# A change to a kernel

A Trainium2 kernel in raw Bass. Each change is traced through the code before it is run; then its result is given, and at the end why.

## The inputs

From the reference program:

~~~python
kernel_name = 'mk_adaln_ffn_d1_seqx_r4_936328'
_drawn_inputs = setup_inputs
def setup_inputs(seed: int=0):
    np.random.seed(seed)
    _w = jnp.asarray
    def _rec_inputs():
        import jax
        import jax.numpy as jnp
        _rk = jax.random.key(seed)
        x = -1.394e-06 + 0.9999 * jax.random.normal(jax.random.fold_in(_rk, 1), (16, 256, 512), jnp.float32)
        _lenS = 256 - jax.random.randint(jax.random.fold_in(_rk, 7), (16,), 0, max(1, 256 // 4) + 1, jnp.int32)
        _lenS2 = 256 - jax.random.randint(jax.random.fold_in(_rk, 8), (16,), 0, max(1, 256 // 4) + 1, jnp.int32)
        cond_2048 = -0.00499425 + 1.0058 * jax.random.normal(jax.random.fold_in(_rk, 11), (16, 512), jnp.float32)
        return (x, cond_2048)
    x, cond_2048 = _rec_inputs()
    def _L0_cond_setup():
        import jax, jax.numpy as jnp
        import numpy as np
        B, T, D = (16, 128, 512)
        key = jax.random.key(seed)
        k0, k1, k2, k3 = jax.random.split(key, 4)
        scale = 1.0 / np.sqrt(D)
        return {'initial_state': jax.random.normal(k0, (B, D), jnp.float32), 'inputs': jax.random.normal(k1, (B, T, D), jnp.float32), 'W_ih': jax.random.normal(k2, (D, 3 * D), jnp.float32) * scale, 'W_hh': jax.random.normal(k3, (D, 3 * D), jnp.float32) * scale, 'b_ih': jnp.zeros((3 * D,), jnp.float32), 'b_hh': jnp.zeros((3 * D,), jnp.float32)}
    _L0_cond_all = _L0_cond_setup()
    _L0_cond_in = {k: v for k, v in _L0_cond_all.items() if k in ('W_ih', 'W_hh', 'b_ih', 'b_hh')}
    del _L0_cond_all
    def _L0_ffn_setup():
        import jax, jax.numpy as jnp
        import numpy as np
        TOP_K = 2
        key = jax.random.key(seed)
        ks = jax.random.split(key, 5)
        B, T, D, E, H = (4, 512, 512, 8, 352)
        s = 1.0 / np.sqrt(D)
        sh = 1.0 / np.sqrt(H)
        return {'x': jax.random.normal(ks[0], (B, T, D), dtype=jnp.float32), 'Wg': jax.random.normal(ks[1], (E, D), dtype=jnp.float32) * s, 'W1': jax.random.normal(ks[2], (E, H, D), dtype=jnp.float32) * s, 'W2': jax.random.normal(ks[3], (E, H, D), dtype=jnp.float32) * s, 'W3': jax.random.normal(ks[4], (E, D, H), dtype=jnp.float32) * sh}
    _L0_ffn_all = _L0_ffn_setup()
    _L0_ffn_in = {k: v for k, v in _L0_ffn_all.items() if k in ('Wg', 'W1', 'W2', 'W3')}
    del _L0_ffn_all
    return {'x': x, 'cond_2048': cond_2048, 'L0_cond_W_ih': _L0_cond_in['W_ih'], 'L0_cond_W_hh': _L0_cond_in['W_hh'], 'L0_cond_b_ih': _L0_cond_in['b_ih'], 'L0_cond_b_hh': _L0_cond_in['b_hh'], 'L0_ffn_Wg': _L0_ffn_in['Wg'], 'L0_ffn_W1': _L0_ffn_in['W1'], 'L0_ffn_W2': _L0_ffn_in['W2'], 'L0_ffn_W3': _L0_ffn_in['W3']}
def setup_inputs(seed=0):
    import zlib
    import numpy as np
    out = dict(_drawn_inputs(seed))
    spreads = {'L0_cond_b_ih': (0.0, 0.1), 'L0_cond_b_hh': (0.0, 0.323)}
    factors = {'cond_2048': 3.616}
    for name, (base, spread) in spreads.items():
        noise = np.random.default_rng([zlib.crc32(name.encode()), seed]).standard_normal(out[name].shape)
        drawn = base * np.exp(spread * noise) if base else spread * noise
        out[name] = jnp.asarray(drawn.astype(out[name].dtype))
    for name, factor in factors.items():
        out[name] = (out[name] * factor).astype(out[name].dtype)
    return out
~~~

## The kernel

This version passes the check below. Lines that stand in the diff are not repeated here, as marked.

~~~python
from contextlib import ExitStack
import concourse.bass as bass
from concourse import mybir
F32 = mybir.dt.float32
F32R = mybir.dt.float32r
F16 = mybir.dt.float16
I32 = mybir.dt.int32
U32 = mybir.dt.uint32
ALU = mybir.AluOpType
ACT = mybir.ActivationFunctionType
AX_X = mybir.AxisListType.X
AX_XY = mybir.AxisListType.XY
RMAX = bass.bass_isa.ReduceOp.max
P = 128
def gru_moe_kernel(nc, x_feat, x_tok, h0_feat, w_hh, b_feat, w_gate, w_units, w_inproj, out):
    CHUNKS, _, K, TOK = x_feat.shape
    B = h0_feat.shape[2]
    D = K * P
# ... lines 19 to 46 stand in the diff
    FFN_OPS = 4
    with ExitStack() as ctx:
        def sb(name, shape, dt=F32):
            return ctx.enter_context(nc.sbuf_tensor(name, shape, dt))
        def ps(name, shape):
            return ctx.enter_context(nc.psum_tensor(name, shape, F32))
        def sem(name):
            return ctx.enter_context(nc.semaphore(name))
        ident = sb("ident", [P, P])
        iota_e = sb("iota_e", [P, E])
        zeros_r = sb("zeros_r", [P, P], F32R)
        whh = sb("whh", [P, 2, K, M * P], F16)
        bias = sb("bias", [P, 2, M])
        gi_bias = sb("gi_bias", [P, M])
        bhn = sb("bhn", [P, K, B])
        wg_raw = sb("wg_raw", [P, K, E])
        wg = sb("wg", [P, K, P], F32R)
        mags = sb("mags", [P, 8])
        spare = sb("spare", [P, 1])
        sc = sb("sc", [P, 8])
        h_now = sb("h_now", [P, 2, K, B])
        h_parts = sb("h_parts", [P, K, 2, B], F16)
        h_log = sb("h_log", [P, K, TOK])
        rz1 = sb("rz1", [P, 2 * K, B])
        rz = sb("rz", [P, 2 * K, B])
        rzs = sb("rzs", [P, 2 * K, B])
        hn1 = sb("hn1", [P, K, B])
        hn = sb("hn", [P, K, B])
        rh = sb("rh", [P, K, B])
        npre = sb("npre", [P, K, B])
        nt = sb("nt", [P, K, B])
        zh = sb("zh", [P, K, B])
        omz = sb("omz", [P, K, B])
        nmix = sb("nmix", [P, K, B])
        x_raw = sb("x_raw", [P, K, TOK])
        x_split = sb("x_split", [P, 2, K, TOK], F32R)
        wi_split = sb("wi_split", [P, 2, UCOLS], F32R)
        gi = sb("gi", [P, 2, M, TOK])
# ... lines 85 to 91 stand in the diff
        hid_split = sb("hid_split", [P, 2, 2, TOK], F32R)
        scT = sb("scT", [2 * E, TOK])
        score = sb("score", [P, TT, E])
        score1 = sb("score1", [P, TT, E])
        top = sb("top", [P, TT, 8])
        top_i = sb("top_i", [P, TT, 8], U32)
        top_f = sb("top_f", [P, TT, 8])
        gap = sb("gap", [P, TT])
        prob = sb("prob", [P, 2, TT])
        w_1 = sb("w_1", [P, TT, E])
        w_2 = sb("w_2", [P, TT, E])
        w_te = sb("w_te", [P, TT, E])
        wT = sb("wT", [E, TOK])
        w_exp = sb("w_exp", [P, 2, TOK])
        y_sb = sb("y_sb", [P, TT, D])
        w_dram = nc.dram_tensor("w_scratch", [E, TOK], F32, kind="Internal").ap()
        y_ps = ps("y_ps", [P, TT, 512])
        a_ps = ps("a_ps", [P, 512])
# ... lines 110 to 115 stand in the diff
        mag_ready = sem("mag_ready")
        gh_ready = sem("gh_ready")
        gru_ops = sem("gru_ops")
        sig_rz = sem("sig_rz")
        tanh_n = sem("tanh_n")
# ... lines 121 to 132 stand in the diff
        a_mm = sem("a_mm")
        b_mm = sem("b_mm")
        sig_a = sem("sig_a")
        ffn_ops = sem("ffn_ops")
        hid_hi = sem("hid_hi")
        f_hi = sem("f_hi")
        f_lo = sem("f_lo")
        score_mm = sem("score_mm")
        route_ops = sem("route_ops")
        score_T = sem("score_T")
        probs = sem("probs")
        w_T = sem("w_T")
        wT_out = sem("wT_out")
        w_loaded = [sem("w_even_loaded"), sem("w_odd_loaded")]
        y_read = sem("y_read")
        xres_loaded = sem("xres_loaded")
        stored = sem("stored")
# ... lines 150 to 165 stand in the diff
                group(CHUNKS - 1, g, True, False, True)
            finish(CHUNKS - 1)
            start(CHUNKS, False, True)
            with eng.Fori(0, GROUPS) as g:
                group(CHUNKS, g, False, False, True)
            finish(CHUNKS)
        def step_no(c, g, s):
# ... lines 173 to 183 stand in the diff
                eng.wait_ge(const_ready, 2)
            else:
                nc.vector.memset(spare[:], 0.0)
        block = ctx.enter_context(nc.Block())
        @block.sync
        def _(sp):
            sp.dma_start(whh_raw[:], w_hh).then_inc(loaded, 16)
# ... lines 191 to 226 stand in the diff
            pool.wait_ge(const_ready, 1)
            nc.gpsimd.affine_select(out=ident[:], in_=ident[:], compare_op=ALU.not_equal, fill=1.0,
                                    base=0, pattern=[[-1, P]], channel_multiplier=1
                                    ).then_inc(const_ready, 1)
            pool.wait_ge(const_ready, 2)
            pool.wait_ge(setup, 3)
            nc.gpsimd.partition_all_reduce(mags[:, 4:5], mags[:, 2:3], P, RMAX).then_inc(mag_ready, 1)
            nc.gpsimd.partition_all_reduce(mags[:, 5:6], mags[:, 3:4], P, RMAX).then_inc(mag_ready, 1)
            for f in range(CHUNKS):
                if f:
                    pool.wait_ge(stored, 16 * f)
                pool.dma_start(y_sb[:], x_tok[bass.ds(f * TOK, TOK), :].rearrange(
                    "(t p) d -> p t d", p=P)).then_inc(xres_loaded, 16)
                pool.wait_ge(route_ops, N_ROUTE * (f + 1))
                if f:
                    for e in range(2):
                        pool.wait_ge(w_loaded[e], 16 * (E // 2) * f)
# ... lines 244 to 306 stand in the diff
                            nc.scalar.activation(sig[:], a_ps[:], ACT.Sigmoid, scale=scale(SC_IH)
                                                 ).then_inc(sig_a, 1)
                            if i + 1 < UG:
                                split_wu(c, g, i + 1)
# ... lines 311 to 321 stand in the diff
            def chain(ins):
                done[0] += 1
                ins.then_inc(setup, 1)
# ... lines 325 to 330 stand in the diff
            chain(V.tensor_scalar(mags[:, 3:4], mags[:, 3:4], 1.0, None, ALU.max))
            dve.wait_ge(mag_ready, 2)
            chain(V.tensor_scalar(mags[:, 4:6], mags[:, 4:6], 2.0 ** -40, None, ALU.max))
            chain(V.tensor_scalar(sc[:, SC_PW:SC_PH + 1].bitcast(I32), mags[:, 4:6].bitcast(I32),
                                  0x7F800000, None, ALU.bitwise_and))
            chain(V.tensor_scalar(sc[:, SC_W:SC_H + 1].bitcast(I32), sc[:, SC_PW:SC_PH + 1].bitcast(I32),
                                  -1.0, float((127 + 14 + 127) << 23), ALU.mult, ALU.add))
            chain(V.tensor_scalar(sc[:, SC_IH:SC_IH + 1], scale(SC_PH), 2.0 ** -14, None, ALU.mult))
            chain(V.tensor_scalar(sc[:, SC_INV:SC_INV + 1], scale(SC_PW), 2.0 ** -14, scale(SC_IH),
                                  ALU.mult, ALU.mult))
            chain(V.tensor_scalar(sc[:, SC_NH:SC_NH + 1], scale(SC_H), -1.0, None, ALU.mult))
            chain(V.tensor_scalar(whh[:, 0], whh_raw[:], scale(SC_W), None, ALU.mult))
            chain(V.scalar_tensor_tensor(out=whh[:, 1], in0=whh_raw[:], scalar=scale(SC_W),
                                         in1=whh[:, 0], op0=ALU.mult, op1=ALU.subtract))
            chain(V.tensor_scalar(h_now[:, 0], h_now[:, 1], scale(SC_H), None, ALU.mult))
            chain(V.tensor_copy(h_parts[:, :, 0], h_now[:, 0]))
            chain(V.tensor_tensor(h_parts[:, :, 1], h_now[:, 0], h_parts[:, :, 0], ALU.subtract))
            chain(V.tensor_copy(gi_bias[:], bias[:, 0]))
            chain(V.tensor_tensor(gi_bias[:, 0:2 * K], bias[:, 0, 0:2 * K], bias[:, 1, 0:2 * K], ALU.add))
            chain(V.tensor_copy(bhn[:], bias[:, 1, 2 * K:M].unsqueeze(2).to_broadcast([P, K, B])))
            chain(V.memset(zeros_r[:].bitcast(F32), 0.0))
            for k in range(K):
                V.tensor_copy(wg[:, k], zeros_r[:].bitcast(F32))
            for e in range(E):
                chain(V.memset(iota_e[:, e:e + 1], float(e)))
# ... lines 356 to 375 stand in the diff
                    ins.then_inc(route_ops, 1)
                    n[0] += 1
# ... lines 378 to 386 stand in the diff
                settle(nc.vector)
                for t in range(TT):
                    op(V.max(top[:, t], score[:, t]), t == TT - 1)
                settle(nc.vector)
                for t in range(TT):
# ... lines 392 to 397 stand in the diff
                                       ALU.is_equal, ALU.mult), False)
                for t in range(TT):
                    op(V.tensor_scalar(w_2[:, t], iota_e[:], top_f[:, t, 1:2], prob[:, 1, t:t + 1],
                                       ALU.is_equal, ALU.mult), t == TT - 1)
# ... lines 402 to 419 stand in the diff
                at = g * (GS * B) + s * B
# ... lines 421 to 431 stand in the diff
                after(RZ_A)
                op(V.scalar_tensor_tensor(out=rz[:], in0=gh_ps[:, 0:2 * K, 1, :], scalar=inv,
                                          in1=rz1[:], op0=ALU.mult, op1=ALU.add))
                op(V.scalar_tensor_tensor(out=hn1[:], in0=gh_ps[:, 2 * K:M, 0, :], scalar=inv,
                                          in1=bhn[:], op0=ALU.mult, op1=ALU.add))
                after(HN_A)
                op(V.scalar_tensor_tensor(out=hn[:], in0=gh_ps[:, 2 * K:M, 1, :], scalar=inv,
                                          in1=hn1[:], op0=ALU.mult, op1=ALU.add))
                after(HN_B)
                dve.wait_ge(sig_rz, t + 1)
                op(V.tensor_tensor(rh[:], rzs[:, 0:K], hn[:], ALU.mult))
                after(R_HN)
                op(V.tensor_tensor(npre[:], rh[:], gi_c[:, 2 * K:M], ALU.add))
                op(V.tensor_tensor(zh[:], rzs[:, K:2 * K], h_now[:, now], ALU.mult))
                op(V.tensor_scalar(omz[:], rzs[:, K:2 * K], scale(SC_NH), scale(SC_H), ALU.mult, ALU.add))
                after(ONE_Z)
                dve.wait_ge(tanh_n, t + 1)
                op(V.tensor_tensor(nmix[:], nt[:], omz[:], ALU.mult))
                after(N_MIX)
                op(V.tensor_tensor(h_now[:, new], nmix[:], zh[:], ALU.add))
                after(H_NEW)
                op(V.tensor_copy(h_parts[:, :, 0], h_now[:, new]))
                after(H_HI)
# ... lines 455 to 490 stand in the diff
                                            ).then_inc(ffn_ops, 1)
            def finish(c):
                f = c - 1
                dve.wait_ge(wu_used, SPLITS + UNITS * (f + 1))
# ... lines 495 to 509 stand in the diff
                            mm = pe.matmul(gh_ps[:, m].rearrange("p a b -> p (a b)"),
                                           whh[:, part, k, m * P:(m + 1) * P],
# ... lines 512 to 535 stand in the diff
                        mm = pe.matmul(dst[:], wu_split[:, u % SPLITS, a, col + k * P:col + (k + 1) * P],
                                       f_split[:, b, k], start=(i == 0 and k == 0),
                                       stop=(i == 2 and k == K - 1))
                mm.then_inc(signal, 1)
            def down(c, g, u):
                n = unit_no(c, g, u)
                pe.wait_ge(ffn_ops, FFN_OPS * (n + 1) + HID_LO)
                for t in range(TT):
                    for a, b in PARTS:
                        mm = pe.matmul(y_ps[:, t], hid_split[:, u % 2, a, t * P:(t + 1) * P],
# ... lines 546 to 591 stand in the diff
    import concourse.bacc as bacc
    from concourse import mybir as mb
    from concourse.bass_utils import run_bass_kernel_spmd
    x = np.asarray(x)
# ... lines 596 to 620 stand in the diff
        "x_feat": x_feat,
        "x_tok": x_tok,
        "h0_feat": feat(np.asarray(cond_2048).T),
        "w_hh": feat(np.asarray(L0_cond_W_hh)),
        "b_feat": b_feat,
        "w_gate": feat(np.asarray(L0_ffn_Wg).T),
# ... lines 627 to 633 stand in the diff
    gru_moe_kernel(nc, *args, y)
    r = run_bass_kernel_spmd(nc, [{f"in_{n}": a for n, a in arrays.items()}], core_ids=[0])
    return np.ascontiguousarray(r.results[0]["out_y"].reshape(T, B, D).transpose(1, 0, 2))
~~~

## The check

Each version is built for the chip and then run in the instruction-level simulator with its race detector on. The run must end, and the outputs must be finite and agree with the reference within bounds. A version can fail by a data race, a semaphore race, a deadlock, NaN or inf, wrong values, a read of memory that it has not written, or a refusal by the build. The simulator fills memory that was never written with NaN and refuses most reads of bytes that still belong to an earlier tile. The race detector takes semaphore waits and drains, with what follows from them, as order. Queue order serves between TensorE's matmuls and transposes, except in the row-tile case below; on another engine it does not order a compute instruction's write after an earlier compute instruction's read, whatever the distance. It also counts as data races, when nothing orders them, two engines on one PSUM bank and 32-partition quadrant, reads included; two matmuls from different row tiles of one tiling mode into one bank and quadrant; and two Pool instructions in which different Q7 cores both read or both write the same 16 partitions, the cores being counted from each operand's start partition. A wait on an engine's compute instruction covers its earlier compute instructions. Most reads of SBUF or PSUM bytes last written under another tensor's name are refused, padding included.

## Change 1, to the kernel above

~~~diff
--- before.py
+++ after.py
@@ -19,28 +19,35 @@
     M = 3 * K
     E = w_gate.shape[2]
     UNITS = w_units.shape[0]
-    PER_E = UNITS // E
-    GROUPS = w_inproj.shape[0]
+    GROUPS = 2
     STEPS = TOK // B
     GS = STEPS // GROUPS
     UG = UNITS // GROUPS
-    MG = M // GROUPS
+    EG = E // GROUPS
+    HE = UNITS * P // E
+    WI = w_inproj.shape[0]
+    MW = M // WI
+    assert WI == 2 + GROUPS and UG * P == EG * HE
     TT = TOK // P
     W1, W2, W3 = 0, K * P, 2 * K * P
     UCOLS = 3 * K * P
     SPLITS = 3
-    assert UG % SPLITS == 0 and UG % 2 == 0 and MG * K * P == UCOLS
-    BLOCKS = [
-        [("A", 0), ("B", 0), ("G", 0)],
-        [("A", 1), ("B", 1), ("Y", 0)],
-        [("A", 2), ("B", 2)],
-        [("Y", 1), ("A", 3), ("B", 3)],
-        [("G", 1), ("Y", 2), ("A", 4)],
-        [("B", 4), ("Y", 3)],
-        [("A", 5), ("B", 5), ("Y", 4)],
-        [("G", 2), ("Y", 5)],
-    ]
-    assert GS == len(BLOCKS)
+    assert MW * K * P == UCOLS and UG % 2 == 1 and EG % 2 == 0
+    order = []
+    for u in range(UG):
+        order += [("A", u), ("B", u)] + [("Y", u - 1)] * (u > 0)
+        order += [("G", (u - 3) // 3)] * (u in (3, 6))
+    order += [("G", MW - 1), ("Y", UG - 1)]
+    BLOCKS = [order[len(order) * s // GS:len(order) * (s + 1) // GS] for s in range(GS)]
+    def experts_of(u):
+        rows = []
+        for e in range(u * P // HE, ((u + 1) * P - 1) // HE + 1):
+            r0, r1 = max(0, e * HE - u * P), min(P, (e + 1) * HE - u * P)
+            if r0 == 32 and r1 > 64:
+                rows.append((e, r0, 64))
+                r0 = 64
+            rows.append((e, r0, r1))
+        return rows
     (RZ_A, RZ_B, HN_A, HN_B, R_HN, N_PRE, Z_H, ONE_Z, N_MIX, H_NEW, H_HI, H_LO, H_LOG) = range(1, 14)
     GRU_OPS = 13
     (SILU, GATED, WEIGHTED, HID_LO) = range(1, 5)
@@ -85,7 +92,7 @@
         assert M * TOK == K * M * P
         whh_raw = gi[:, 1].rearrange("p a b -> p (a b)").rearrange("p (k m) -> p k m", k=K)
         f_split = sb("f_split", [P, 2, K, TOK], F32R)
-        w_raw = sb("w_raw", [P, UCOLS])
+        w_raw = sb("w_raw", [P, 2, UCOLS])
         wu_split = sb("wu_split", [P, SPLITS, 2, UCOLS], F32R)
         sig = sb("sig", [P, TOK])
         hid = sb("hid", [P, TOK])
@@ -110,6 +117,7 @@
         b_ps = ps("b_ps", [P, 512])
         gh_ps = ps("gh_ps", [P, M, 2, B])
         misc_ps = ps("misc_ps", [P, 512])
+        GI_BANKS = (misc_ps, b_ps, misc_ps)
         loaded = sem("loaded")
         const_ready = sem("const_ready")
         setup = sem("setup")
@@ -121,12 +129,12 @@
         x_loaded = sem("x_loaded")
         x_hi = sem("x_hi")
         x_lo = sem("x_lo")
-        wi_loaded = sem("wi_loaded")
+        wi_loaded = [sem("wi_loaded_0"), sem("wi_loaded_1")]
         wi_hi = sem("wi_hi")
         wi_lo = sem("wi_lo")
         gi_mm = sem("gi_mm")
         gi_ready = sem("gi_ready")
-        wu_loaded = sem("wu_loaded")
+        wu_loaded = [sem("wu_loaded_0"), sem("wu_loaded_1")]
         wu_hi = sem("wu_hi")
         wu_lo = sem("wu_lo")
         wu_used = sem("wu_used")
@@ -150,16 +158,21 @@
         SC_W, SC_H, SC_INV, SC_IH, SC_NH, SC_PW, SC_PH = range(7)
         def scale(i):
             return sc[:, i:i + 1]
-        def walk(eng, start, group, finish):
+        def walk(eng, prep, start, group, finish):
+            prep(0, False)
+            start(-1, True, False)
             with eng.Fori(0, GROUPS) as g:
                 group(-1, g, False, True, False)
+            prep(1, False)
             start(0, True, False)
             with eng.Fori(0, GROUPS) as g:
                 group(0, g, True, True, False)
+            prep(2, False)
             with eng.Fori(1, CHUNKS - 1) as c:
                 start(c, True, True)
                 with eng.Fori(0, GROUPS) as g:
                     group(c, g, True, True, True)
+                prep(c + 2, True)
                 finish(c)
             start(CHUNKS - 1, False, True)
             with eng.Fori(0, GROUPS) as g:
@@ -173,11 +186,15 @@
             return c * STEPS + g * GS + s
         def unit_no(c, g, u):
             return (c - 1) * UNITS + g * UG + u
-        def piece_no(c, g, j):
-            return (c + 1) * M + g * MG + j
-        def group_no(c, g):
-            return (c + 1) * GROUPS + g
+        def wi_no(c, p):
+            return (c + 1) * WI + p
+        def gate_no(c, p, j):
+            return (c + 1) * M + p * MW + j
+        CREDIT = 1
+        def prev_in_ring(n, u):
+            return n - SPLITS if u >= SPLITS else n - u - (UG - u) % SPLITS - ((UG - u) % SPLITS == 0) * SPLITS
         N_ROUTE = 6 + 2 * TT + 3 * TT
+        GAP = 5 + 2 * TT
         N_SETUP = 20 + E
         def settle(eng):
             if eng is nc.sync:
@@ -191,36 +208,40 @@
             sp.dma_start(h_now[:, 1], h0_feat).then_inc(loaded, 16)
             sp.dma_start(bias[:], b_feat).then_inc(loaded, 16)
             sp.dma_start(wg_raw[:], w_gate).then_inc(loaded, 16)
-            def load_x(n):
+            def prep(n, ffn):
                 settle(nc.sync)
-                sp.wait_ge(x_lo, n)
-                sp.dma_start(x_raw[:], x_feat[bass.ds(n, 1)].rearrange("o p k t -> (o p) k t")
+                sp.wait_ge(x_lo, n + CREDIT)
+                sp.dma_start(x_raw[:], x_feat[bass.ds(n % CHUNKS, 1)].rearrange("o p k t -> (o p) k t")
                              ).then_inc(x_loaded, 16)
+                load_wi(wi_no(n - 1, 0), 0, 0, wi_no(n - 1, 0), (n - 2) * UNITS - 1 if ffn else None)
+            def load_wi(w, row, slot, wi_split_no, units):
+                settle(nc.sync)
+                sp.wait_ge(wi_lo, wi_split_no + CREDIT)
+                if units is not None:
+                    settle(nc.sync)
+                    sp.wait_ge(wu_lo, units + 1 + CREDIT)
+                sp.dma_start(w_raw[:, slot], w_inproj[bass.ds(row, 1)].rearrange("o p n -> (o p) n")
+                             ).then_inc(wi_loaded[slot], 16)
             def start(c, proj, ffn):
                 if proj:
-                    load_x(c + 1)
+                    load_wi(wi_no(c, 1), 1, 1, wi_no(c, 0), unit_no(c, 0, 0) if ffn else None)
             def group(c, g, rec, proj, ffn):
                 if proj:
-                    settle(nc.sync)
-                    sp.wait_ge(wi_lo, group_no(c, g))
-                    if ffn:
-                        settle(nc.sync)
-                        sp.wait_ge(wu_lo, unit_no(c, g, 0))
-                    sp.dma_start(w_raw[:], w_inproj[bass.ds(g, 1)].rearrange("o p n -> (o p) n")
-                                 ).then_inc(wi_loaded, 16)
+                    load_wi(wi_no(c, 2 + g), 2 + g, 0, wi_no(c, 1 + 2 * g), unit_no(c, g, 0) - 1 if ffn else None)
                 if ffn:
                     for u in range(UG):
                         n = unit_no(c, g, u)
                         settle(nc.sync)
-                        sp.wait_ge(wu_lo, n)
-                        if proj and u == 0:
+                        sp.wait_ge(wu_lo, n + (u == 0) + CREDIT)
+                        if proj and u < 2:
                             settle(nc.sync)
-                            sp.wait_ge(wi_lo, group_no(c, g) + 1)
-                        sp.dma_start(w_raw[:],
+                            sp.wait_ge(wi_lo, wi_no(c, 2 + g) + u + CREDIT)
+                        elif not proj and u == 1:
+                            sp.wait_ge(wi_lo, CHUNKS * WI + 1 + CREDIT)
+                        sp.dma_start(w_raw[:, (u + 1) % 2],
                                      w_units[bass.ds(g * UG + u, 1)].rearrange("o p n -> (o p) n")
-                                     ).then_inc(wu_loaded, 16)
-            load_x(0)
-            walk(sp, start, group, lambda c: None)
+                                     ).then_inc(wu_loaded[(u + 1) % 2], 16)
+            walk(sp, prep, start, group, lambda c: None)
         @block.gpsimd
         def _(pool):
             nc.gpsimd.memset(ident[:], 0.0).then_inc(const_ready, 1)
@@ -244,63 +265,69 @@
                 pool.dma_start(w_dram, wT[:]).then_inc(wT_out, 16)
                 pool.wait_ge(wT_out, 16 * (f + 1))
                 for e in range(E):
-                    n = f * UNITS + (e - 1) * PER_E
-                    if e == 0:
-                        pool.wait_ge(ffn_ops, FFN_OPS * (f * UNITS + 1))
-                    if e > 1:
-                        pool.wait_ge(ffn_ops, FFN_OPS * (n + 1))
+                    last = UNITS * f - 1 if e < 2 else UNITS * f + ((e - 1) * HE - 1) // P
+                    pool.wait_ge(ffn_ops, FFN_OPS * (last + 1) + WEIGHTED)
                     pool.dma_start(w_exp[:, e % 2], w_dram[e:e + 1, :].to_broadcast([P, TOK])
                                    ).then_inc(w_loaded[e % 2], 16)
-                pool.wait_ge(y_read, TT * (f + 1))
+                pool.wait_ge(y_read, TT * (f + 1) + CREDIT)
                 pool.dma_start(out[bass.ds(f * TOK, TOK), :].rearrange("(t p) d -> p t d", p=P),
                                y_sb[:]).then_inc(stored, 16)
             pool.wait_ge(stored, 16 * CHUNKS)
         @block.scalar
         def _(act):
+            def prep(n, ffn):
+                act.wait_ge(x_loaded, 16 * (n + 1))
+                act.wait_ge(gi_mm, M * n + CREDIT)
+                nc.scalar.copy(x_split[:, 0], x_raw[:]).then_inc(x_hi, 1)
+                split_wi(n - 1, 0, 0)
+            def split_wi(c, p, slot):
+                there = c + 2 if slot else (c + 1) * (WI - 1) + (p - 1 if not isinstance(p, int) or p else 0) + 1
+                act.wait_ge(wi_loaded[slot], 16 * there)
+                act.wait_ge(gi_mm, gate_no(c, p, 0) + CREDIT)
+                nc.scalar.copy(wi_split[:, 0], w_raw[:, slot]).then_inc(wi_hi, 1)
+            def split_wu(c, g, u):
+                n = unit_no(c, g, u)
+                there = ((c - 1) * GROUPS + g) * ((UG + (u + 1) % 2) // 2) + u // 2 + 1
+                act.wait_ge(wu_loaded[(u + 1) % 2], 16 * there)
+                act.wait_ge(wu_used, prev_in_ring(n, u) + 1 + SPLITS)
+                nc.scalar.copy(wu_split[:, u % SPLITS, 0], w_raw[:, (u + 1) % 2]).then_inc(wu_hi, 1)
+            def take_gi(c, p, j, src):
+                act.wait_ge(gi_mm, gate_no(c, p, j) + 1 + CREDIT)
+                m = p * MW + j
+                nc.scalar.activation(gi[:, bass.ds((c + 1) % 2, 1), bass.ds(m, 1), :], src[:], ACT.Identity,
+                                     bias=gi_bias[:, bass.ds(m, 1)]).then_inc(gi_ready, 1)
             def start(c, proj, ffn):
-                if proj:
-                    split_x(c + 1)
                 if ffn:
                     f = c - 1
-                    act.wait_ge(gru_ops, GRU_OPS * STEPS * c)
-                    act.wait_ge(b_mm, UNITS * f)
+                    act.wait_ge(gru_ops, GRU_OPS * STEPS * c + CREDIT)
+                    act.wait_ge(b_mm, UNITS * f + CREDIT)
                     nc.scalar.copy(f_split[:, 0], h_log[:]).then_inc(f_hi, 1)
-                    act.wait_ge(route_ops, (N_ROUTE) * f + N_ROUTE - 3 * TT - 1)
+                if proj:
+                    for j in range(MW):
+                        take_gi(c, 0, j, GI_BANKS[j])
+                    split_wi(c, 1, 1)
+                if ffn:
+                    act.wait_ge(route_ops, N_ROUTE * f + GAP)
                     nc.scalar.activation(prob[:, 0], gap[:], ACT.Sigmoid).then_inc(probs, 1)
                     nc.scalar.activation(prob[:, 1], gap[:], ACT.Sigmoid, scale=-1.0).then_inc(probs, 1)
-            def split_x(n):
-                act.wait_ge(x_loaded, 16 * (n + 1))
-                act.wait_ge(gi_mm, M * n)
-                nc.scalar.copy(x_split[:, 0], x_raw[:]).then_inc(x_hi, 1)
-            def split_wi(c, g):
-                act.wait_ge(wi_loaded, 16 * (group_no(c, g) + 1))
-                act.wait_ge(gi_mm, piece_no(c, g, 0))
-                nc.scalar.copy(wi_split[:, 0], w_raw[:]).then_inc(wi_hi, 1)
-            def split_wu(c, g, u):
-                n = unit_no(c, g, u)
-                act.wait_ge(wu_loaded, 16 * (n + 1))
-                act.wait_ge(wu_used, n + 1)
-                nc.scalar.copy(wu_split[:, u % SPLITS, 0], w_raw[:]).then_inc(wu_hi, 1)
+                if proj:
+                    for j in range(MW):
+                        take_gi(c, 1, j, GI_BANKS[j])
             def group(c, g, rec, proj, ffn):
-                if proj:
-                    split_wi(c, g)
                 if ffn:
                     split_wu(c, g, 0)
+                if proj:
+                    split_wi(c, 2 + g, 0)
                 for s in range(GS):
                     if rec:
                         t = step_no(c, g, s)
-                        act.wait_ge(gru_ops, GRU_OPS * t + RZ_B)
+                        act.wait_ge(gru_ops, GRU_OPS * t + RZ_B + CREDIT)
                         nc.scalar.activation(rzs[:], rz[:], ACT.Sigmoid).then_inc(sig_rz, 1)
-                        act.wait_ge(gru_ops, GRU_OPS * t + N_PRE)
+                        act.wait_ge(gru_ops, GRU_OPS * t + N_PRE + CREDIT)
                         nc.scalar.activation(nt[:], npre[:], ACT.Tanh).then_inc(tanh_n, 1)
                     for kind, i in BLOCKS[s]:
                         if kind == "G" and proj:
-                            n = piece_no(c, g, i)
-                            act.wait_ge(gi_mm, n + 1)
-                            nc.scalar.activation(gi[:, bass.ds((c + 1) % 2, 1), bass.ds(g * MG + i, 1), :],
-                                                 misc_ps[:], ACT.Identity,
-                                                 bias=gi_bias[:, bass.ds(g * MG + i, 1)]
-                                                 ).then_inc(gi_ready, 1)
+                            take_gi(c, 2 + g, i, misc_ps)
                         if kind == "A" and ffn:
                             n = unit_no(c, g, i)
                             act.wait_ge(a_mm, n + 1)
@@ -311,11 +338,11 @@
                         if kind == "B" and ffn:
                             n = unit_no(c, g, i)
                             act.wait_ge(ffn_ops, FFN_OPS * (n + 1) + WEIGHTED)
-                            act.wait_ge(wu_used, n + 2)
+                            act.wait_ge(wu_used, n + SPLITS - (1 if i else 0))
                             nc.scalar.copy(hid_split[:, i % 2, 0], hid[:]).then_inc(hid_hi, 1)
+            act.sem_inc(gi_ready, CREDIT)
             act.wait_ge(setup, N_SETUP)
-            split_x(0)
-            walk(act, start, group, lambda c: None)
+            walk(act, prep, start, group, lambda c: None)
         @block.vector
         def _(dve):
             done = [0]
@@ -325,6 +352,9 @@
                 dve.wait_ge(setup, done[0])
             V = nc.vector
             dve.sem_inc(ffn_ops, FFN_OPS)
+            dve.sem_inc(wu_lo, 1 + CREDIT)
+            for credited in (x_lo, wi_lo, gru_ops, y_read):
+                dve.sem_inc(credited, CREDIT)
             dve.wait_ge(loaded, 64)
             chain(V.tensor_reduce(mags[:, 2:3], whh_raw[:], AX_XY, ALU.max, apply_absolute_value=True))
             chain(V.tensor_reduce(mags[:, 3:4], h_now[:, 1], AX_XY, ALU.max, apply_absolute_value=True))
@@ -356,20 +386,22 @@
             chain(V.tensor_copy(wg[:, :, 0:E], wg_raw[:]))
             chain(V.tensor_tensor(wg[:, :, E:2 * E], wg_raw[:], wg[:, :, 0:E].bitcast(F32), ALU.subtract))
             assert done[0] == N_SETUP, done[0]
-            def split_x(n):
+            def prep(n, ffn):
                 dve.wait_ge(x_hi, n + 1)
                 V.tensor_tensor(x_split[:, 1], x_raw[:], x_split[:, 0].bitcast(F32), ALU.subtract
                                 ).then_inc(x_lo, 1)
-            def split_wi(c, g):
-                dve.wait_ge(wi_hi, group_no(c, g) + 1)
-                V.tensor_tensor(wi_split[:, 1], w_raw[:], wi_split[:, 0].bitcast(F32), ALU.subtract
+                split_wi(n - 1, 0, 0)
+            def split_wi(c, p, slot):
+                dve.wait_ge(wi_hi, wi_no(c, p) + 1)
+                V.tensor_tensor(wi_split[:, 1], w_raw[:, slot], wi_split[:, 0].bitcast(F32), ALU.subtract
                                 ).then_inc(wi_lo, 1)
             def split_wu(c, g, u):
                 dve.wait_ge(wu_hi, unit_no(c, g, u) + 1)
-                V.tensor_tensor(wu_split[:, u % SPLITS, 1], w_raw[:],
+                V.tensor_tensor(wu_split[:, u % SPLITS, 1], w_raw[:, (u + 1) % 2],
                                 wu_split[:, u % SPLITS, 0].bitcast(F32), ALU.subtract
                                 ).then_inc(wu_lo, 1)
-            def route(f):
+            def route(c, proj):
+                f = c - 1
                 base = N_ROUTE * f
                 n = [0]
                 def op(ins, wait=True):
@@ -378,9 +410,11 @@
                     if wait:
                         dve.wait_ge(route_ops, base + n[0])
                 dve.wait_ge(score_mm, f + 1)
-                op(V.tensor_copy(scT[:], misc_ps[0:2 * E, :]), False)
+                op(V.tensor_copy(scT[:], a_ps[0:2 * E, :]), False)
+                if proj:
+                    split_wi(c, 1, 1)
                 dve.wait_ge(score_T, f + 1)
-                halves = misc_ps[:, 0:TT * 2 * E].rearrange("p (t e) -> p t e", t=TT)
+                halves = b_ps[:, 0:TT * 2 * E].rearrange("p (t e) -> p t e", t=TT)
                 op(V.tensor_scalar(score1[:], halves[:, :, 0:E], scale(SC_IH), None, ALU.mult))
                 op(V.scalar_tensor_tensor(out=score[:], in0=halves[:, :, E:2 * E], scalar=scale(SC_IH),
                                           in1=score1[:], op0=ALU.mult, op1=ALU.add))
@@ -392,6 +426,7 @@
                     op(V.max_index(top_i[:, t], top[:, t], score[:, t]), t == TT - 1)
                 op(V.tensor_copy(top_f[:], top_i[:]))
                 op(V.tensor_tensor(gap[:], top[:, :, 0], top[:, :, 1], ALU.subtract))
+                assert n[0] == GAP
                 dve.wait_ge(probs, 2 * (f + 1))
                 for t in range(TT):
                     op(V.tensor_scalar(w_1[:, t], iota_e[:], top_f[:, t, 0:1], prob[:, 0, t:t + 1],
@@ -402,18 +437,17 @@
                 for t in range(TT):
                     op(V.tensor_tensor(w_te[:, t], w_1[:, t], w_2[:, t], ALU.add), False)
                 dve.wait_ge(w_T, f + 1)
-                dve.wait_ge(wT_out, 16 * f)
-                op(V.tensor_copy(wT[:], misc_ps[0:E, :]), False)
+                dve.wait_ge(xres_loaded, 16 * c)
+                op(V.tensor_copy(wT[:], a_ps[0:E, :]), False)
                 assert n[0] == N_ROUTE, n[0]
             def start(c, proj, ffn):
-                if proj:
-                    split_x(c + 1)
-                if ffn:
-                    f = c - 1
-                    dve.wait_ge(f_hi, f + 1)
+                if ffn:
+                    dve.wait_ge(f_hi, c)
                     V.tensor_tensor(f_split[:, 1], h_log[:], f_split[:, 0].bitcast(F32), ALU.subtract
                                     ).then_inc(f_lo, 1)
-                    route(f)
+                    route(c, proj)
+                elif proj:
+                    split_wi(c, 1, 1)
             def gru_step(c, g, s):
                 t = step_no(c, g, s)
                 now, new = s % 2, (s + 1) % 2
@@ -421,11 +455,11 @@
                 gi_c = gi[:, bass.ds(c % 2, 1), :, bass.ds(at, B)].rearrange("p o m b -> p (o m) b")
                 inv = scale(SC_INV)
                 def after(k):
-                    dve.wait_ge(gru_ops, GRU_OPS * t + k)
+                    dve.wait_ge(gru_ops, GRU_OPS * t + k + CREDIT)
                 def op(ins):
                     ins.then_inc(gru_ops, 1)
                 if s == 0:
-                    dve.wait_ge(gi_ready, M * (c + 1))
+                    dve.wait_ge(gi_ready, M * (c + 1) + CREDIT)
                 dve.wait_ge(gh_ready, t + 1)
                 op(V.scalar_tensor_tensor(out=rz1[:], in0=gh_ps[:, 0:2 * K, 0, :], scalar=inv,
                                           in1=gi_c[:, 0:2 * K], op0=ALU.mult, op1=ALU.add))
@@ -455,36 +489,37 @@
                 op(V.tensor_tensor(h_parts[:, :, 1], h_now[:, new], h_parts[:, :, 0], ALU.subtract))
                 op(V.tensor_copy(h_log[:, :, bass.ds(at, B)], h_now[:, new]))
             def group(c, g, rec, proj, ffn):
-                if proj:
-                    split_wi(c, g)
                 if ffn:
                     split_wu(c, g, 0)
+                if proj:
+                    split_wi(c, 2 + g, 0)
                 for s in range(GS):
                     if rec:
                         gru_step(c, g, s)
                     for kind, i in BLOCKS[s] if ffn else []:
                         n = unit_no(c, g, i)
+                        at = FFN_OPS * (n + 1)
                         if kind == "A":
                             dve.wait_ge(sig_a, n + 1)
-                            dve.wait_ge(ffn_ops, FFN_OPS * (n + 1))
+                            dve.wait_ge(ffn_ops, at)
                             V.scalar_tensor_tensor(out=hid[:], in0=a_ps[:], scalar=scale(SC_IH),
                                                    in1=sig[:], op0=ALU.mult, op1=ALU.mult
                                                    ).then_inc(ffn_ops, 1)
-                            if i + 1 < UG:
-                                split_wu(c, g, i + 1)
                         if kind == "B":
-                            at = FFN_OPS * (n + 1)
-                            dve.wait_ge(b_mm, n + 1)
+                            dve.wait_ge(b_mm, n + 1 + CREDIT)
                             dve.wait_ge(ffn_ops, at + SILU)
                             V.scalar_tensor_tensor(out=hid[:], in0=b_ps[:], scalar=scale(SC_IH),
                                                    in1=hid[:], op0=ALU.mult, op1=ALU.mult
                                                    ).then_inc(ffn_ops, 1)
-                            e = i // PER_E
-                            if i % PER_E == 0:
-                                dve.wait_ge(w_loaded[e], 16 * ((c - 1) * (E // 2) + g + 1))
-                            dve.wait_ge(ffn_ops, at + GATED)
-                            V.tensor_tensor(hid[:], hid[:], w_exp[:, e],
-                                            ALU.mult).then_inc(ffn_ops, 1)
+                            for e, r0, r1 in experts_of(i):
+                                if e * HE >= i * P:
+                                    dve.wait_ge(w_loaded[e % 2], 16 * ((c - 1) * (E // 2) + g * (EG // 2) + e // 2 + 1))
+                                if r0 == 0:
+                                    dve.wait_ge(ffn_ops, at + GATED)
+                                ins = V.tensor_tensor(hid[r0:r1], hid[r0:r1], w_exp[r0:r1, e % 2], ALU.mult)
+                            ins.then_inc(ffn_ops, 1)
+                            if i + 1 < UG:
+                                split_wu(c, g, i + 1)
                             dve.wait_ge(hid_hi, n + 1)
                             V.tensor_tensor(hid_split[:, i % 2, 1], hid[:],
                                             hid_split[:, i % 2, 0].bitcast(F32), ALU.subtract
@@ -495,15 +530,16 @@
                 dve.wait_ge(xres_loaded, 16 * (f + 1))
                 for t in range(TT):
                     V.tensor_tensor(y_sb[:, t], y_ps[:, t], y_sb[:, t], ALU.add).then_inc(y_read, 1)
-            split_x(0)
-            walk(dve, start, group, finish)
+            walk(dve, prep, start, group, finish)
         @block.tensor
         def _(pe):
             PARTS = ((0, 0), (0, 1), (1, 0))
             pe.sem_inc(wu_used, SPLITS)
+            for credited in (gi_mm, b_mm):
+                pe.sem_inc(credited, CREDIT)
             def recur(c, g, s):
                 t = step_no(c, g, s)
-                pe.wait_ge(gru_ops, GRU_OPS * t)
+                pe.wait_ge(gru_ops, GRU_OPS * t + CREDIT)
                 for m in range(M):
                     for k in range(K):
                         for part in range(2):
@@ -512,24 +548,27 @@
                                            h_parts[:, k].rearrange("p a b -> p (a b)"),
                                            start=(k == 0 and part == 0), stop=(k == K - 1 and part == 1))
                 mm.then_inc(gh_ready, 1)
-            def project(c, g, j):
-                n = piece_no(c, g, j)
+            def project(c, p, j, dst, before):
                 if j == 0:
-                    pe.wait_ge(x_lo, c + 2)
-                    pe.wait_ge(wi_lo, group_no(c, g) + 1)
-                pe.wait_ge(gi_ready, n)
+                    pe.wait_ge(x_lo, c + 2 + CREDIT)
+                    pe.wait_ge(wi_lo, wi_no(c, p) + 1 + CREDIT)
+                pe.wait_ge(gi_ready, gate_no(c, p, j) + 1 - before + CREDIT)
                 for i, (a, b) in enumerate(PARTS):
                     for k in range(K):
-                        mm = pe.matmul(misc_ps[:], wi_split[:, a, (j * K + k) * P:(j * K + k + 1) * P],
+                        mm = pe.matmul(dst[:], wi_split[:, a, (j * K + k) * P:(j * K + k + 1) * P],
                                        x_split[:, b, k], start=(i == 0 and k == 0),
                                        stop=(i == 2 and k == K - 1))
                 mm.then_inc(gi_mm, 1)
-            def up(c, g, u, dst, col, signal):
+            def up(c, g, u, dst, col, signal, proj):
                 n = unit_no(c, g, u)
                 if signal is a_mm:
-                    pe.wait_ge(wu_lo, n + 1)
+                    if u == 0:
+                        pe.wait_ge(route_ops, N_ROUTE * c)
+                    pe.wait_ge(wu_lo, n + 2 + CREDIT)
                     pe.wait_ge(ffn_ops, FFN_OPS * n + SILU)
                 else:
+                    if u == 0 and proj:
+                        pe.wait_ge(gi_ready, gate_no(c, 1, 2) + CREDIT)
                     pe.wait_ge(ffn_ops, FFN_OPS * n + GATED)
                 for i, (a, b) in enumerate(PARTS):
                     for k in range(K):
@@ -546,46 +585,66 @@
                                        wu_split[:, u % SPLITS, b, W3:W3 + D],
                                        start=False, stop=True, skip_group_check=True)
                 mm.then_inc(wu_used, 1)
-            def start(c, proj, ffn):
-                if not ffn:
-                    return
-                f = c - 1
-                pe.wait_ge(y_read, TT * f)
-                for t in range(TT):
-                    pe.matmul(y_ps[:, t], zeros_r[:], wg[:].rearrange("p k n -> p (k n)"), start=True, stop=True,
-                              skip_group_check=True)
+            def scores(f):
                 pe.wait_ge(f_lo, f + 1)
-                pe.wait_ge(gi_ready, M * (c + 1) if not isinstance(c, int) or c < CHUNKS else M * CHUNKS)
+                pe.wait_ge(ffn_ops, FFN_OPS * (UNITS * f + 1))
                 for b in range(2):
                     for k in range(K):
-                        mm = pe.matmul(misc_ps[:], wg[:, k], f_split[:, b, k],
+                        mm = pe.matmul(a_ps[:], wg[:, k], f_split[:, b, k],
                                        start=(b == 0 and k == 0), stop=(b == 1 and k == K - 1))
                 mm.then_inc(score_mm, 1)
                 pe.wait_ge(route_ops, N_ROUTE * f + 1)
                 for t in range(TT):
-                    mm = pe.matmul(misc_ps[:, t * 2 * E:(t + 1) * 2 * E], scT[:, t * P:(t + 1) * P],
-                                      ident[0:2 * E, 0:2 * E])
+                    mm = pe.matmul(b_ps[:, t * 2 * E:(t + 1) * 2 * E], scT[:, t * P:(t + 1) * P],
+                                   ident[0:2 * E, 0:2 * E])
                 mm.then_inc(score_T, 1)
+            def clear_y(f):
+                pe.wait_ge(y_read, TT * f + CREDIT)
+                for t in range(TT):
+                    pe.matmul(y_ps[:, t], zeros_r[:], wg[:].rearrange("p k n -> p (k n)"), start=True, stop=True,
+                              skip_group_check=True)
+            def weights_T(f):
                 pe.wait_ge(route_ops, N_ROUTE * (f + 1) - 1)
                 for t in range(TT):
-                    mm = pe.matmul(misc_ps[0:E, t * P:(t + 1) * P], w_te[:, t], ident[:])
+                    mm = pe.matmul(a_ps[0:E, t * P:(t + 1) * P], w_te[:, t], ident[:])
                 mm.then_inc(w_T, 1)
+            def start(c, proj, ffn):
+                if proj:
+                    project(c, 0, 0, GI_BANKS[0], 1)
+                    if ffn:
+                        pe.wait_ge(ffn_ops, FFN_OPS * (UNITS * (c - 1) + 1))
+                    project(c, 0, 1, GI_BANKS[1], 2)
+                    project(c, 0, 2, GI_BANKS[2], 2)
+                if ffn:
+                    if proj:
+                        pe.wait_ge(gi_ready, gate_no(c, 0, 2) + CREDIT)
+                    scores(c - 1)
+                    clear_y(c - 1)
+                if proj:
+                    project(c, 1, 0, GI_BANKS[0], 1)
+                    if ffn:
+                        pe.wait_ge(route_ops, N_ROUTE * (c - 1) + 4)
+                    project(c, 1, 1, GI_BANKS[1], 2)
+                if ffn:
+                    weights_T(c - 1)
+                if proj:
+                    project(c, 1, 2, GI_BANKS[2], 2)
             def group(c, g, rec, proj, ffn):
                 for s in range(GS):
                     if rec:
                         recur(c, g, s)
                     for kind, i in BLOCKS[s]:
                         if kind == "G" and proj:
-                            project(c, g, i)
+                            project(c, 2 + g, i, misc_ps, 1)
                         elif kind == "A" and ffn:
-                            up(c, g, i, a_ps, W1, a_mm)
+                            up(c, g, i, a_ps, W1, a_mm, proj)
                         elif kind == "B" and ffn:
-                            up(c, g, i, b_ps, W2, b_mm)
+                            up(c, g, i, b_ps, W2, b_mm, proj)
                         elif kind == "Y" and ffn:
                             down(c, g, i)
             pe.wait_ge(setup, N_SETUP)
             pe.wait_ge(const_ready, 2)
-            walk(pe, start, group, lambda c: None)
+            walk(pe, lambda n, ffn: None, start, group, lambda c: None)
 def kernel(x, cond_2048, L0_cond_W_ih, L0_cond_W_hh, L0_cond_b_ih, L0_cond_b_hh,
            L0_ffn_Wg, L0_ffn_W1, L0_ffn_W2, L0_ffn_W3):
     import numpy as np
@@ -596,25 +655,20 @@
     B, T, D = x.shape
     K, M = D // P, 3 * D // P
     E, H, _ = np.asarray(L0_ffn_W1).shape
-    STEPS, GROUPS = 32, 4
+    STEPS, WI = 32, 4
     CHUNKS, TOK = T // STEPS, STEPS * B
-    HP = -(-H // P)
     x_tok = np.ascontiguousarray(x.transpose(1, 0, 2)).reshape(T * B, D)
     x_feat = np.ascontiguousarray(x_tok.reshape(CHUNKS, TOK, K, P).transpose(0, 3, 2, 1))
     def feat(w):
         return np.ascontiguousarray(w.reshape(K, P, -1).transpose(1, 0, 2))
-    def padded(w):
-        out = np.zeros((E, HP * P, D), w.dtype)
-        out[:, :H] = w
-        return out.reshape(E * HP, P, D)
-    w1, w2 = padded(np.asarray(L0_ffn_W1)), padded(np.asarray(L0_ffn_W2))
-    w3 = padded(np.asarray(L0_ffn_W3).transpose(0, 2, 1))
+    w1, w2 = np.asarray(L0_ffn_W1).reshape(E * H, D), np.asarray(L0_ffn_W2).reshape(E * H, D)
+    w3 = np.asarray(L0_ffn_W3).transpose(0, 2, 1).reshape(-1, P, D)
     def up_unit(w):
         return w.reshape(-1, P, K, P).transpose(0, 3, 2, 1).reshape(-1, P, K * P)
     w_units = np.ascontiguousarray(np.concatenate([up_unit(w1), up_unit(w2), w3], axis=2))
     w_ih = np.asarray(L0_cond_W_ih)
     w_inproj = np.ascontiguousarray(
-        w_ih.reshape(K, P, GROUPS, M // GROUPS, P).transpose(2, 1, 3, 0, 4)).reshape(GROUPS, P, -1)
+        w_ih.reshape(K, P, WI, M // WI, P).transpose(2, 1, 3, 0, 4)).reshape(WI, P, -1)
     b_feat = np.ascontiguousarray(
         np.stack([np.asarray(L0_cond_b_ih), np.asarray(L0_cond_b_hh)]).reshape(2, M, P).transpose(2, 0, 1))
     arrays = {
@@ -627,7 +681,7 @@
         "w_units": w_units,
         "w_inproj": w_inproj,
     }
-    nc = bacc.Bacc("TRN2", target_bir_lowering=False, num_devices=1, dynamic_dma_scratch_size=8192)
+    nc = bacc.Bacc("TRN2", target_bir_lowering=False, num_devices=1, dynamic_dma_scratch_size=4096)
     args = [nc.dram_tensor(f"in_{n}", a.shape, mb.dt.from_np(a.dtype), kind="ExternalInput").ap()
             for n, a in arrays.items()]
     y = nc.dram_tensor("out_y", (T * B, D), mb.dt.float32, kind="ExternalOutput").ap()
~~~

### Trace

1. Hunks in order.
- Constants: GROUPS=2, WI=4, MW=3; `BLOCKS` is generated and `experts_of` added.
- `w_raw` gets two slots.
- `GI_BANKS` = misc, b, misc.
- `wi_loaded` and `wu_loaded` become one semaphore per slot.
- `walk` gains `prep`.
- Numbering helpers, CREDIT and GAP.
- SP loads; Pool's `w_exp` waits; ACT splits and `take_gi`.
- DVE credits, splits, route banks, the `wT` wait and WEIGHTED by rows.
- PE `project`, `scores`, `clear_y`, `weights_T`.
- Host packing without padding; DMA scratch 8192 to 4096.

2. Shapes. K=4, M=12, E=8, CHUNKS=8, TOK=512. UNITS=8*352/128=22, UG=11, EG=4, HE=352. Asserts: 11*128=4*352; 3*4*128=1536; 11 odd, 4 even. `order` has 22+10+2+2=36 entries over 16 blocks. Host arrays reshape to 22 units and 4 `w_inproj` rows, with columns (j*K+k)*P as `project` reads them. The shapes agree.

3. Space, in bytes per partition. ident through sc 28276; h_now, h_parts, h_log to 37236; gate temporaries to 40820; x_raw 49012; x_split 65396; wi_split 77684; gi 126836; f_split 143220; w_raw 155508; wu_split 192372; sig and hid 196468; hid_split 204660; routing tiles and wT to 209828; w_exp 213924; y_sb 222116. With 4096 scratch the total is 226212, against 229376 (224 KiB in the Trainium skill's SBUF page). About 3 KiB is left, enough for small padding. A 128-partition, 4-row Pool DMA is 512 runs, about 32 per engine; the smaller ring should hold that. PSUM is unchanged at 4+1+1+1+1 banks.

4. Is a `w_raw` slot overwritten early? `wu_lo` starts at 2, so value v means v-2 splits. Unit u uses slot (u+1)%2. `sp.wait_ge(wu_lo, n + (u == 0) + CREDIT)` gives n-1 splits for u>0, so unit n-2 is done; for u=0 it gives n, so the prior u=10 (slot 1) is done. Projection p=2+g into slot 0 needs X-1 splits, X being the group's first unit: u=9 is finished. `prep(c+2)` needs 22c-1 splits, again u=9. Row 1 into slot 1 needs all 22(c-1). Conversely, u=0 waits for p=1's split, and u=1 for p=2+g's. For c=7, `CHUNKS * WI + 1 + CREDIT`=34: 32 normal splits, one from `prep(8)`, one credit, so it is reachable and guards slot 0. `x_feat` index 8%8=0 stays in bounds. Every reuse has its wait.

5. Load counts. Slot 0 takes p=0,2,3, so `there`=(c+1)*3+1,2,3; slot 1 takes c+2. Units: slot 1 six per group, slot 0 five, matching `(UG + (u + 1) % 2) // 2`. Each next load waits for the previous split, so two transfers never share a semaphore in flight.

6. Ring of `wu_split` with UG=11. `prev_in_ring` gives base-2 for u=0 (u=9), base-1 for u=1 (u=10), base-3 for u=2 (u=8). All have the same u%3. `wu_used` starts at 3 and the wait is prev+4, so that `down` is finished. ACT reaches split(i+1) in block A i; PE has issued Y(i-2) by then, so no cycle. `hid_split`: u=10 and the next u=0 share slot 0; the wait n+3 for i=0 means down n-1 is done, and n+2 otherwise means n-2 is done. The odd count is handled.

7. PSUM in `start`, c=1. Piece (0,0) to misc with all pieces taken. Before piece (0,1) to b_ps, `ffn_ops` ≥ 4*(22(c-1)+1) closes old GATED reads. Piece (0,2) to misc waits for gi_ready g0+2, that is, one credit plus pieces through (0,0). `scores` writes a_ps after that `ffn_ops` value; the transposes write b_ps after gi_ready at gate_no(c,0,2)+1, so (0,1) has been read. Piece (1,1) to b_ps waits for route_ops +4, past the third op, `score`, the last reader of b_ps. `weights_T` writes a_ps after op 25. The first A waits for `N_ROUTE * c`, so `wT` has been copied out. The first B waits for pieces through (1,1). With no projection (c=7,8) the route_ops and ffn_ops waits cover the same banks. Different engines therefore do not meet in a bank.

8. Can `start` deadlock? ACT: f_hi, takes for p0, split p1, wait GAP, probs, takes for p1. GAP=13: scT, two scores, four max, four index, top_f, gap. DVE: f_lo, scT, split p1, score_T, then route. PE: p0, scores, transposes, clear, p1. DVE's split needs wi_hi, which needs three p0 products that PE issues before `scores`. PE's p1 needs that split, which DVE issues before waiting for score_T. ACT's GAP wait needs transposes, already issued before p1; PE's last piece needs (1,0) taken, after probs, and `weights_T` needs probs too. Every dependency points backward.

9. `wT`: the wait on `wT_out` became `xres_loaded, 16 * c`. Is the old DMA read still ordered? Pool issues that transfer after waiting `stored` 16*f, and before that it waited `wT_out` for the prior chunk. The order follows transitively, and `stored` depends only on an earlier `finish`.

10. Expert rows. Unit 2: e0 0–96, e1 96–128. Unit 5 splits at 64. Unit 8: e2 0–32, e3 32–64 and 64–128. Both SBUF inputs start on one partition. Loads are awaited in units 0, 2, 5, 8 with index 2g+e//2+1. Pool's reuse at e=2 waits for WEIGHTED of unit (352-1)//128=2, and each later one likewise; for f=0, e<2 the value 3 is under the credit 4. Only the last slice increments, and it covers the earlier ones. DVE's split between WEIGHTED and HID_LO needs wu_hi, which ACT issues in A before its B copy, so no cycle.

11. `h_log`: DVE's f_lo read before its own later write is closed through f_lo, `scores`, `score_mm`, on which DVE waits. `gi` slot reuse is closed by ACT's gru_ops wait at 416c+1. `x_split` and `wi_split` rewrites wait for gi_mm at 12n+1, credit included. The `gru_ops` waits all carry the credit consistently, and the 16-step group keeps the h_now parity.

12. Nothing traced leaves an open access, an unreachable wait or a misplaced value. The riskiest new access is b_ps shared by projection, score transposes and B products, closed by the waits of step 7, `pe.wait_ge(route_ops, N_ROUTE * (c - 1) + 4)` and the gi_ready waits among them. What remains is the small margin of space. The forecast is a pass.

Verdict before the run: it passes the check (chance of passing: 81 in 100).

### Result

The version passed the check.

## Why change 1 passed

A near version failed with a data race:

~~~text
RaceCondition: Single-core race (core 0)
WRITE(w_raw) without proper synchronization with prior op WRITE(w_raw) that updates wi_loaded_0 to 400, but this WRITE only waited on wi_loaded_0 >= 384. Both are SDMA packets (numbered per (queue, engine) ring, over the whole run, in the order their producers registered them): prior is packets on HWDGE queue of SP (qSPDynamicHW) engines 0,1,2,3,4,5,6,7,8,9,10,11,12,13,14,15 (#177 on engine 0); current is packets on HWDGE queue of SP (qSPDynamicHW) engines 0,1,2,3,4,5,6,7,8,9,10,11,12,13,14,15 (#179 on engine 0): same ring (engine 0), but no packet from #177 up to (not including) #179 carries  [cut]
[cut]
~~~

From that version to this one:

~~~diff
--- before.py
+++ after.py
@@ -237,4 +237,6 @@
                             settle(nc.sync)
                             sp.wait_ge(wi_lo, wi_no(c, 2 + g) + u + CREDIT)
+                        elif not proj and u == 1:
+                            sp.wait_ge(wi_lo, CHUNKS * WI + 1 + CREDIT)
                         sp.dma_start(w_raw[:, (u + 1) % 2],
                                      w_units[bass.ds(g * UG + u, 1)].rearrange("o p n -> (o p) n")
~~~

The weak point is the leftover projection load. In the loop's last pass, c=6, `prep(c + 2, True)` still runs `prep(8)`: it reloads row 0 into `w_raw` slot 0, although chunks 7 and 8 project nothing. That is the twenty-fifth slot-0 projection load: 24 earlier ones give 384, this one 400, the message's two numbers.

In chunk 7, unit u=0 goes to slot 1 and u=1 to slot 0. For u=1, n=133, so `sp.wait_ge(wu_lo, n + (u == 0) + CREDIT)` asks for 134: two initial credits plus 132 splits, units 0 to 131. That says nothing about `prep(8)`. With `proj` false, the other `wi_lo` wait is skipped.

`sp.wait_ge(wi_lo, CHUNKS * WI + 1 + CREDIT)` asks for 34: one credit, 32 splits of chunks -1 to 6, and the split made by `prep(8)`. ACT starts that split only after `wi_loaded[0]` reaches 400, so the load has landed and been read.

Without those two lines the detector reports the write-write pair; #177 is likely `prep(8)`'s load and #179 unit 1. The deciding rule, stated by the message and the Trainium skill's DMA page, is that a shared ring does not order two writes; a completion wait does.

The trace in hindsight. Step 4 decided it: it quoted this wait, counted 34 as 32 plus one plus one, and showed it guards slot 0; step 12 instead named `b_ps` as the riskiest access.

Two small false statements. Step 10, "index 2g+e//2+1", drops the term 4(c-1): the count is 4(c-1)+2g+e//2+1, right as printed only for c=1. Step 11, "`x_split` and `wi_split` rewrites wait for gi_mm at 12n+1", holds for `x_split` and piece row 0; `wi_split` generally waits for 12(c+1)+3p+1. Neither alters a conclusion.

Step 3's byte total, 226212, recounts; its "the smaller ring should hold that" was a guess. The pass settles it and the space margin for the build and simulator; a chip was not run.

To carry over. When a prefetch runs one trip past the last use in a double-buffered load scheme, check that the next writer of that slot waits for the unused load, including on the path where the usual wait is skipped.
